# A change to a kernel

A Trainium2 kernel in raw Bass. Each change is traced through the code before it is run; then its result is given, and at the end why.

## The inputs

From the reference program:

~~~python
kernel_name = 'mk_adj_ffn_d1_adj_r2_02df37'
~~~

The reference program's inputs, by name, type and shape:

~~~text
x: float32 [128, 128, 256]
adj: float32 [128, 128, 128]
L0_gnn_Wv: float32 [256, 256]
L0_gnn_bv: float32 [256]
L0_gnn_aw: float32 [512, 1]
L0_gnn_ab: float32 [1]
L0_gnn_Wk: float32 [3, 256, 256]
L0_gnn_bk: float32 [3, 256]
L0_ffn_switch_w: float32 [16, 256]
L0_ffn_switch_b: float32 [16]
L0_ffn_expert_w: float32 [16, 256, 256]
L0_ffn_expert_b: float32 [16, 256]
~~~

## The kernel

This version passes the check below. Parts that the changes do not touch are left out, as marked.

~~~python
from contextlib import ExitStack
import concourse.bass as bass
from concourse import mybir
P = 128
ALU = mybir.AluOpType
ACT = mybir.ActivationFunctionType
F32 = mybir.dt.float32
F32R = mybir.dt.float32r
BF16 = mybir.dt.bfloat16
U32 = mybir.dt.uint32
I32 = mybir.dt.int32
AX_X = mybir.AxisListType.X
# ... lines 13 to 16 left out
BODY = 16
G = 4
FILL_AT = 1
NOWHERE = 1.0e6
LAG_X1 = 2
# ... lines 22 to 27 left out
FIRST_STEP = 4
LAG_TILE = 16
LOADED = 16
def graph_then_experts(nc, x, adj, WvT, bv, aw, ab, Wk, bk, swT, sb_, ewT, eb, out):
    B, N, D = x.shape
    KT = D // P
    E = swT.shape[1]
# ... lines 35 to 40 left out
    ROW = D + 4
    NMR, RSTD, PROB, TOKEN = D, D + 1, D + 2, D + 3
# ... lines 43 to 45 left out
    RB, RI, RY = 4, 8, 8
    EPP = 2
    NB = BODY // G
    NG = B // G
    WOVEN = B + 1 - FIRST_STEP * G - LAG_TILE
    STEPPED = (NG - FIRST_STEP) * G
    LASTS = 2 * E - 1
# ... lines 53 to 59 stand in the diff
        def psum(name):
            return ctx.enter_context(nc.psum_tensor(name, [P, 512], F32))
        def sem(name):
            return ctx.enter_context(nc.semaphore(name))
        ps_z0 = [psum("ps_z0a"), psum("ps_z0b")]
        ps_z12 = [psum("ps_z12a"), psum("ps_z12b")]
        ps_xt = psum("ps_xt")
        ps_t = psum("ps_t")
        ps_lg = [psum("ps_lga"), psum("ps_lgb")]
        ps_set = ps_lg[1]
        ps_log, ps_tile = ps_lg
        ps_bx = [*ps_z12, ps_tile]
        ps_by = ps_z0
        ident = sb("ident", [P, P])
# ... lines 74 to 80 stand in the diff
        lent = sb("lent", [P, RY, D])
        wvt = lent[:, 4:4 + KT, :]
        awt = sb("awt", [P, 2, KT])
        bvt = sb("bvt", [P, KT])
        bvb = lent[:, 6, :].rearrange("p (t m) -> p t m", t=KT)
        abt = sb("abt", [P, 1])
# ... lines 87 to 91 left out
        w12h = sb("w12h", [P, KT, 2 * D], F32R)
        w12l = sb("w12l", [P, KT, 2 * D], F32R)
        lent_w = sb("lent_w", [P, KT * W0C])
        w0r = lent_w[:].rearrange("p (t d) -> p t d", t=KT)
        w0h = sb("w0h", [P, KT, W0C], F32R)
        w0l = sb("w0l", [P, KT, W0C], F32R)
# ... lines 98 to 108 stand in the diff
        xin = sb("xin", [P, BODY, D])
        ain = sb("ain", [P, BODY, N])
        rows = sb("rows", [P, BODY, ROW])
        rin = sb("rin", [P, RI, ROW])
        od = sb("od", [P, 2 * G, D])
        st1 = sb("st1", [P, 2, 6])
# ... lines 115 to 120 left out
        xth = sb("xth", [P, RB, D], F32R)
        xtl = sb("xtl", [P, RB, D], F32R)
# ... lines 123 to 157 left out
        tab_row = sb("tab_row", [P, NT], U32)
        tab_exp = sb("tab_exp", [P, NT], U32)
# ... lines 160 to 181 left out
        d_w12 = sem("d_w12")
        d_w0 = sem("d_w0")
        d_bk = sem("d_bk")
        d_r = sem("d_r")
        s_w12l = sem("s_w12l")
        s_w0l = sem("s_w0l")
# ... lines 188 to 196 stand in the diff
        d_fill = sem("d_fill")
        d_scat = [sem(f"d_scat{q}") for q in range(NB)]
        d_out = [sem(f"d_out{q}") for q in range(2)]
        s_fill = sem("s_fill")
        s_passed = sem("s_passed")
        s_pc = sem("s_pc")
# ... lines 203 to 228 left out
        s_x1 = sem("s_x1")
# ... lines 230 to 248 left out
        s_odw = sem("s_odw")
# ... lines 250 to 253 left out
        s_tab = sem("s_tab")
        d_row = [sem(f"d_row{r}") for r in range(RI)]
# ... lines 256 to 259 left out
        b_y = sem("b_y")
# ... lines 261 to 272 left out
        def valid(it, rel):
            return not isinstance(it, int) or 0 <= it * BODY + rel < B
        def ge(eng, s, value):
            if not isinstance(value, int) or value > 0:
                eng.wait_ge(s, value)
        def alone(eng):
            eng.sem_inc(s_passed, 1)
# ... lines 280 to 285 left out
        def step_of(i):
            return min(i // G, STEPPED // G) + 1
# ... lines 288 to 290 left out
        IT, G30, G31 = PASSES - 1, BODY - 2 * G, BODY - G
        OUT_LEFT = B - LAG_OUT + 1
        fill = rin[:, RI - 1, :]
        ewh_f = ewh[:].rearrange("p e t f -> p (e t f)")
        ewl_f = ewl[:].rearrange("p e t f -> p (e t f)")
# ... lines 296 to 305 left out
        def _(sp):
# ... lines 307 to 309 left out
            def load(c, q):
                sp.dma_start(xin[:, q * G:(q + 1) * G, :], xd[c]).then_inc(d_x[q], 16)
                sp.dma_start(ain[:, q * G:(q + 1) * G, :], ad[c]).then_inc(d_a[q], 16)
            def load_expert(e):
                if e >= EPP:
                    sp.wait_ge(s_ewl, (e - EPP + 1) * KT)
                sp.dma_start(ewr[:, e % EPP], ewT[e].rearrange("(t p) f -> p t f", p=P)).then_inc(d_ew[e % EPP], 16)
            sp.dma_start(xin[:, 0:G, :], xd[0]).then_inc(d_x[0], 16)
            sp.dma_start(wvt, WvT.rearrange("(t p) d -> p t d", p=P)).then_inc(d_v, 16)
            sp.dma_start(awt[:], aw.rearrange("p (h t) -> p h t", h=2)).then_inc(d_v, 16)
            sp.dma_start(bvt[:], bv).then_inc(d_v, 16)
            sp.dma_start(abt[:], ab.rearrange("(a o) -> a o", a=1).to_broadcast([P, 1])).then_inc(d_v, 16)
            sp.dma_start(xin[:, G:2 * G, :], xd[1]).then_inc(d_x[1], 16)
            sp.dma_start(ain[:, 0:G, :], ad[0]).then_inc(d_a[0], 16)
            sp.dma_start(swb[:], sb_.rearrange("(a o) -> a o", a=1).to_broadcast([P, E])).then_inc(d_r, 16)
# ... lines 325 to 343 stand in the diff
                sp.dma_start(outd[c], od[:, par * G:(par + 1) * G, :]).then_inc(d_out[par], 16)
            def load_tile(i):
                if i >= RI:
                    sp.wait_ge(b_fin, i - RI + 1)
                first = sp.value_load(tab_row[0:1, i:i + 1], min_val=0, max_val=TOP)
                sp.dma_start(rin[:, i % RI, :], rowbuf[bass.ds(first, P, E), :]).then_inc(d_row[i % RI], 16)
            def load_step(c):
                sp.wait_ge(d_scat[c % NB], 16 * G * (c // NB + 1))
                if c == FIRST_STEP:
                    sp.wait_ge(d_fill, 16)
                if c >= FIRST_STEP:
                    sp.wait_ge(s_tab, c - FIRST_STEP + 1)
                    for i in range((c - FIRST_STEP) * G, (c - FIRST_STEP + 1) * G):
                        load_tile(i)
            for c in range(NG + 1):
# ... lines 359 to 362 left out
                if 2 * c + 3 < E:
                    load_expert(2 * c + 3)
                if c + NB < NG:
                    sp.wait_ge(s_x1, (c + 1) * G)
                    load(c + NB, c % NB)
# ... lines 368 to 374 stand in the diff
            load_step(NG - 1)
            store(NG - 1)
            sp.wait_ge(s_tab, NG - FIRST_STEP + 1)
            for i in range(STEPPED, NT):
                load_tile(i)
            for par in range(2):
                sp.wait_ge(d_out[par], 16 * (B // G // 2))
            for r in range(RY):
                sp.wait_ge(b_sc[r], 16 * len(range(r, NT, RY)))
        @block.gpsimd
        def _(pool):
            pool.memset(fill, 0.0).then_inc(s_pc, 1)
            pool.wait_ge(s_pc, 1)
            pool.memset(rin[:, RI - 1, TOKEN:ROW], NOWHERE).then_inc(s_fill, 1)
            pool.memset(onesf[:], 1.0).then_inc(s_pc, 1)
            pool.memset(steps_bf[:], float(E)).then_inc(s_pc, 1)
# ... lines 391 to 399 stand in the diff
                               base=0, channel_multiplier=-1).then_inc(s_pc, 1)
            pool.iota(rev[:], pattern=[[0, G], [-1, E]], base=E, channel_multiplier=0,
                      allow_small_or_imprecise_dtypes=True).then_inc(s_pc, 1)
            pool.iota(pos[:, 1, G * E:(G + 1) * E], pattern=[[1, E]], base=0, channel_multiplier=0,
                      allow_small_or_imprecise_dtypes=True).then_inc(s_pc, 1)
            pool.iota(rows[:, 0:G, TOKEN], pattern=[[P, G]], base=0, channel_multiplier=1,
                      allow_small_or_imprecise_dtypes=True).then_inc(s_tok, 1)
            def slot_fn(it, k):
                g = k + LEAD_X0
                if valid(it, g):
                    q = g // G % 2
                    if g % G == 0:
                        pool.wait_ge(s_ve1, bat(it, g) + 1)
                        pool.tensor_tensor(r1[:, q, :], ve1[:, q, :], mhalf[:], ALU.pow).then_inc(s_r1, 1)
                        pool.wait_ge(s_r1, bat(it, g) + 1)
                    ge(pool, s_x0t, it * BODY + g - 1)
# ... lines 416 to 424 stand in the diff
                g = k - LAG_X1 - G
                if g % G == 0 and valid(it, g):
                    row_factors(it, g)
                g = k - LAG_OUT
                if valid(it, g):
                    if it * BODY + g == 0:
                        pool.wait_ge(d_fill, 16)
                        alone(pool)
# ... lines 433 to 435 left out
            def row_factors(it, g):
                r = g % BODY
                pool.wait_ge(s_ve2, bat(it, g) + 1)
                pool.tensor_tensor(rows[:, r:r + G, RSTD], ve2[:, g // G % 2, :], mhalf[:],
                                   ALU.pow).then_inc(s_r2, 1)
            def tokens(it, g):
                r = g % BODY
                pool.wait_ge(s_slot, bat(it, g) + 1)
                if bat(it, g) > 0:
                    pool.wait_ge(s_tok, bat(it, g))
                    alone(pool)
                    rp = (r - G) % BODY
                    pool.tensor_scalar(rows[:, r:r + G, TOKEN], rows[:, rp:rp + G, TOKEN],
                                       float(G * P), None, ALU.add).then_inc(s_tok, 1)
                pool.wait_ge(s_tok, bat(it, g) + 1)
                alone(pool)
            def row_scatter(it, g):
                r = g % BODY
                i = g // G % 2 * G + g % G
                pool.indirect_dma_start(
# ... lines 456 to 461 stand in the diff
                    if i == 0:
                        for b in range(c):
                            pool.wait_ge(d_out[b % 2], 16 * (b // 2 + 1))
                    pool.wait_ge(d_out[c % 2], 16 * (c // 2 + 1))
                pool.wait_ge(b_fin, i + 1)
                pool.indirect_dma_start(
                    out=out.rearrange("g n d -> (g n) d"),
                    out_offset=bass.IndirectOffsetOnAxis(ap=tok[:, i % RY:i % RY + 1], axis=0),
# ... lines 470 to 482 left out
            pool.memset(start[:], 0.0).then_inc(s_tk, 1)
            pool.memset(kept[:], 0.0).then_inc(s_tk, 1)
            pool.memset(step_u[:], 0.0).then_inc(s_tk, 1)
            pool.wait_ge(s_tk, 9)
            pool.iota(step_u[:, :, E - 1], pattern=[[TILE_U, LASTS]], base=TILE_U, channel_multiplier=0,
# ... lines 488 to 495 stand in the diff
            row_scatter(IT, G30)
            row_factors(IT, G31)
            for g in range(G30 + 1, G31):
                row_scatter(IT, g)
            tokens(IT, G31)
            for g in range(G31, BODY):
                row_scatter(IT, g)
            for i in range(WOVEN - 1, NT):
                scatter(i)
        @block.scalar
        def _(act):
# ... lines 507 to 509 left out
            act.wait_ge(s_pc, 2)
            act.activation(e1[:, 0, 0:1], onesf[:, 0:1], ACT.Exp)
            act.dma_start(w0r[:, :, 0:D], Wk[0].rearrange("(t p) d -> p t d", p=P)).then_inc(d_w0, 16)
            def slot_fn(it, k):
                g = k + LEAD_XT
                gx = k - LAG_XFT
                if it == 0 and k == FILL_AT:
                    act.wait_ge(s_fill, 1)
                    act.dma_start(rowbuf[0:E * P].rearrange("(p o) r -> p o r", o=E),
                                  fill.rearrange("p (o r) -> p o r", o=1).to_broadcast([P, E, ROW])).then_inc(d_fill, 16)
                if valid(it, g):
                    act.wait_ge(s_x0t, it * BODY + g + 1)
                    act.copy(xth[:, g % 2, :], ps_xt[:, 0:D]).then_inc(s_x0h, 1)
# ... lines 523 to 538 left out
                if valid(it, g):
                    act.wait_ge(s_st, it * BODY + g + 1)
                    ge(act, s_em, it * BODY + g - 1)
                    act.activation(e1[:, g % 2, :], ps_t[:, 0:P], ACT.Exp, bias=svs[:, g % 2, 1:2])
                    act.activation(e2[:, g % 2, :], ps_t[:, 0:P], ACT.Exp, bias=svs[:, g % 2, 2:3],
# ... lines 544 to 546 left out
                g = k - LAG_X1 - G + 1
                if g % G == 0 and valid(it, g):
                    row_moments(it, g)
                g = k + LEAD_STATS - G
                if g % G == 0 and valid(it, g):
# ... lines 552 to 554 left out
                    act.add(ve1[:, q, :], mv1[:, q * G:(q + 1) * G, 1], EPS).then_inc(s_ve1, 1)
# ... lines 556 to 559 left out
                if m is not None:
                    act.wait_ge(d_ew[m // KT % EPP], 16 * (m // KT // EPP + 1))
                    act.copy(piece(ewh_f, m), staged(m)).then_inc(s_ewh, 1)
# ... lines 563 to 568 left out
            def default_rows(it, g):
                b2 = g // G % 2
                j = g % G
                if j == 0:
                    act.wait_ge(s_slot, bat(it, g) + 1)
                    ge(act, d_out[b2], 16 * (bat(it, g) // 2))
                act.activation(od[:, b2 * G + j, :], rows[:, g % BODY, 0:D], ACT.Identity,
                               bias=oc[:, b2, j:j + 1], scale=oa[:, b2, j:j + 1]).then_inc(s_odw, 1)
            def row_moments(it, g):
                q = g // G % 2
                act.wait_ge(s_mv2, it * BODY + g + G)
                act.mul(nm2[:, q, :], mv2[:, q * G:(q + 1) * G, 0], -1.0)
                act.add(ve2[:, q, :], mv2[:, q * G:(q + 1) * G, 1], EPS).then_inc(s_ve2, 1)
# ... lines 582 to 584 left out
            def norm(i):
                act.wait_ge(d_row[i % RI], 16 * (i // RI + 1))
                ge(act, b_xt, before_in(i) + 1)
                if i == WOVEN:
                    act.wait_ge(s_x0t, B)
                act.activation(x0[:, xr(i), :], rin[:, i % RI, 0:D], ACT.Identity, bias=rin[:, i % RI, NMR:NMR + 1],
                               scale=rin[:, i % RI, RSTD:RSTD + 1]).then_inc(b_xf, 1)
            def high(i):
                act.wait_ge(b_xt, i + 1)
                src = ps_tile if i < WOVEN else ps_bx[i % 3]
                act.copy(xth[:, xr(i), :], src[:, 0:D]).then_inc(b_hi, 1)
            def tile(i):
                if i + 1 < NT:
                    high(i + 1)
                if i + 2 < NT:
# ... lines 600 to 610 left out
            row_moments(IT, G31)
# ... lines 612 to 615 left out
            for i in range(WOVEN, NT):
# ... lines 617 to 621 left out
        def _(dve):
# ... lines 623 to 627 left out
            def remainders():
                for kt in range(KT):
                    dve.wait_ge(s_wh, kt + 1)
                    dve.tensor_tensor(w12l[:, kt, :], w12r[:, kt, :], w12h[:, kt, :].bitcast(F32),
                                      ALU.subtract).then_inc(s_w12l, 1)
            def attention_columns():
# ... lines 634 to 638 left out
                link(dve.tensor_scalar(w0r[:, :, D + 2], w0r[:, :, D + 1], SLOPE, None, ALU.mult))
                link(dve.tensor_copy(w0h[:], w0r))
                dve.tensor_tensor(w0l[:], w0r, w0h[:].bitcast(F32), ALU.subtract).then_inc(s_w0l, 1)
                link(dve.tensor_tensor(csum[:, 0:1], cjs[:, 0:1], cjs[:, 1:2], ALU.add))
                link(dve.tensor_tensor(cvec[:, 1:2], csum[:, 0:1], abt[:], ALU.add))
                link(dve.tensor_scalar(cvec[:, 2:3], cvec[:, 1:2], SLOPE, None, ALU.mult))
            def hop_biases():
                dve.wait_ge(d_bk, 16)
# ... lines 647 to 659 stand in the diff
                def step(lag):
                    c, rest = divmod(it * BODY + k - lag, G)
                    return c if rest == 0 and FIRST_STEP <= c < NG - 1 else None
                counts, chooses = step(LAG_ROUTE + 3), step(LAG_ROUTE + 4)
                names, advances = step(LAG_ROUTE + 5), step(LAG_ROUTE + 6)
                gr = k - LAG_ROUTE
                gp = gr - 1
                routes = gr % G == 0 and valid(it, gr)
                places = gp % G == 0 and valid(it, gp)
                gf = gp - 1
                completes = gf % G == 0 and valid(it, gf)
                g = k - LAG_X1
                if valid(it, g):
                    biased_sum(it, g)
# ... lines 674 to 682 stand in the diff
                    sum_probs(it, gp)
                if completes:
                    norm_field(it, gf)
                g = k + LEAD_XT
                if valid(it, g):
                    dve.wait_ge(s_x0h, n(g))
                    if valid(it, k - LAG_XFT):
                        dve.wait_ge(s_xfe, n(k - LAG_XFT))
                    dve.tensor_tensor(xtl[:, g % 2, :], ps_xt[:, 0:D], xth[:, g % 2, :].bitcast(F32),
                                      ALU.subtract).then_inc(s_x0l, 1)
# ... lines 693 to 699 left out
                    advanced(advances)
                if it * BODY + k == 2:
                    centred()
                if routes:
                    add_bias(it, gr)
                if places:
# ... lines 706 to 714 stand in the diff
                    whole_tiles(counts)
                g = k
                if valid(it, g):
                    dve.wait_ge(s_z0, n(g))
                    dve.tensor_tensor(svs[:, g % 2, :], ps_z0[g % 2][:, D:W0C], cvec[:], ALU.add).then_inc(s_sv, 1)
                if counts is not None:
                    running(counts)
                if chooses is not None:
                    tile_rows(chooses)
                if names is not None:
                    reached(names)
                if routes:
# ... lines 727 to 735 stand in the diff
                if counts is not None:
                    starts(counts)
                    passed(counts)
                if names is not None:
                    limits(names)
# ... lines 741 to 749 left out
                i = woven(it, k)
                if i is not None:
                    low(i)
                m = piece_at(it, k)
                if m is not None:
# ... lines 755 to 760 stand in the diff
                    first_candidate(it, gr)
                g = k
                c = g % 2
                if valid(it, g):
                    dve.wait_ge(s_e, n(g))
# ... lines 766 to 770 left out
                if valid(it, g):
                    dve.wait_ge(s_em, n(g))
                    if g % G == 0:
                        dve.wait_ge(d_a[g // G], 16 * it + 16)
                    dve.tensor_tensor_reduce(al[:, c, :], ain[:, g % BODY, :], em[:, c, :], 1.0, ROW_EPS,
# ... lines 776 to 781 stand in the diff
                if places:
                    own_rows(it, gp)
# ... lines 784 to 790 stand in the diff
                dve.bn_stats(st1[:, g % 2, :], xin[:, g % BODY, :]).then_inc(s_st1, 1)
            def input_moments(it, g):
                dve.wait_ge(s_st1, it * BODY + g + 1)
                alone(dve)
                dve.bn_aggr(mv1[:, g % (2 * G), :], st1[:, g % 2, :]).then_inc(s_mv1, 1)
# ... lines 796 to 812 stand in the diff
            def row_moments(it, g):
                dve.wait_ge(s_st2, it * BODY + g + 1)
                alone(dve)
                dve.bn_aggr(mv2[:, g % (2 * G), :], st2[:, g % 2, :]).then_inc(s_mv2, 1)
            NRO = 11
            def over_experts(v):
                return v.rearrange("p (g o) -> p g o", o=1).to_broadcast([P, G, E])
            def per_expert(v):
                return v.rearrange("p (g e) -> p g e", e=E)
            def centred():
                dve.wait_ge(s_sws, 1)
                dve.scalar_tensor_tensor(
                    swc[:], ps_log[:, 2 * G * E:2 * G * E + E].rearrange("p (o e) -> p o e", o=1)
                    .to_broadcast([P, KT, E]), -1.0 / D, sw[:], ALU.mult, ALU.add).then_inc(s_swc, 1)
            def scaled_logits(it, g):
# ... lines 828 to 831 left out
                dve.tensor_tensor(lg[:], per_expert(ps_log[:, g // G % 2 * G * E:(g // G % 2 + 1) * G * E]),
                                  over_experts(rows[:, r:r + G, RSTD]), ALU.mult).then_inc(s_lgr, 1)
            def add_bias(it, g):
# ... lines 835 to 838 left out
                dve.tensor_tensor(lg[:], lg[:], swb[:].rearrange("p (o e) -> p o e", o=1).to_broadcast([P, G, E]),
                                  ALU.add).then_inc(s_lgb, 1)
# ... lines 841 to 843 left out
            def differences(it, g):
                dve.wait_ge(s_ro, bat(it, g) * NRO + 1)
                dve.tensor_tensor(df[:], lg[:], over_experts(mx[:]), ALU.subtract).then_inc(s_df, 1)
            def candidates(it, g):
                dve.wait_ge(s_df, bat(it, g) + 1)
                dve.scalar_tensor_tensor(wr[:], df[:], 0.0, rev[:], ALU.is_equal, ALU.mult).then_inc(s_ro, 1)
# ... lines 850 to 855 left out
            def sum_probs(it, g):
                dve.wait_ge(s_ex, bat(it, g) + 1)
                dve.tensor_reduce(sx[:], ex[:], AX_X, ALU.add).then_inc(s_ro, 1)
            def probability(it, g):
                r = g % BODY
                dve.wait_ge(s_ro, bat(it, g) * NRO + 4)
                dve.reciprocal(rows[:, r:r + G, PROB], sx[:]).then_inc(s_ro, 1)
            def positions(it, g):
                b2 = g // G % 2
                dve.wait_ge(s_pre, bat(it, g) + 1)
                if not isinstance(it, int) or g + it * BODY > 0:
                    dve.wait_ge(s_pos, bat(it, g))
                dve.tensor_tensor(
                    per_expert(pos[:, b2, :]), per_expert(ps_t[:, 2 * P:2 * P + (G + 1) * E]),
                    pos[:, 1 - b2, G * E:(G + 1) * E].rearrange("p (o e) -> p o e", o=1)
                    .to_broadcast([P, G + 1, E]), ALU.add).then_inc(s_pos, 1)
            def own_positions(it, g):
# ... lines 873 to 875 left out
                dve.tensor_tensor(sel[:], oh[:, b2], per_expert(pos[:, b2, 0:G * E]), ALU.mult).then_inc(s_ro, 1)
            def own_rows(it, g):
                dve.wait_ge(s_ro, bat(it, g) * NRO + 6)
                dve.tensor_reduce(slot[:], sel[:], AX_X, ALU.add).then_inc(s_ro, 1)
            def fields(it, g):
                r = g % BODY
                return bat(it, g), g // G % 2, r, rows[:, r:r + G, :]
            def norm_field(it, g):
                b, b2, r, f = fields(it, g)
                dve.wait_ge(s_r2, b + 1)
                dve.tensor_tensor(f[:, :, NMR], nm2[:, b2, :], f[:, :, RSTD], ALU.mult).then_inc(s_ro, 1)
            def dropped(it, g):
                b, b2, r, f = fields(it, g)
                dve.wait_ge(s_ro, b * NRO + 7)
                dve.tensor_scalar(far[:], slot[:], float(E * CAP), NOWHERE, ALU.is_ge, ALU.mult).then_inc(s_ro, 1)
                dve.tensor_tensor(pr[:], f[:, :, PROB], f[:, :, RSTD], ALU.mult).then_inc(s_ro, 1)
            def default_factors(it, g):
                b, b2, r, f = fields(it, g)
                ge(dve, s_odw, it * BODY + g - G)
                dve.wait_ge(s_ro, b * NRO + 8)
                dve.tensor_tensor(oc[:, b2, :], f[:, :, PROB], f[:, :, NMR], ALU.mult).then_inc(s_ro, 1)
                dve.wait_ge(s_ro, b * NRO + 10)
                dve.tensor_scalar(oa[:, b2, :], pr[:], 1.0, None, ALU.add)
            def row_of_token(it, g):
                b, b2, r, f = fields(it, g)
                ge(dve, d_scat[(r // G - 2) % NB], it * 16 * G + 16 * G * ((g // G - 2) // NB + 1))
                dve.scalar_tensor_tensor(idx[:, b2 * G:(b2 + 1) * G], far[:], float(E * P), slot[:], ALU.add,
                                         ALU.add).then_inc(s_slot, 1)
            NPK = 12
            def by_tile(v, n):
                return v.rearrange("p (t o) -> p t o", o=1).to_broadcast([P, n, E])
            def by_expert(v, n):
                return v.rearrange("p (o e) -> p o e", o=1).to_broadcast([P, n, E])
# ... lines 909 to 912 left out
            def backlog(c):
# ... lines 914 to 918 left out
                dve.scalar_tensor_tensor(left[:], count_of(c), float(TOP), done[:], ALU.min,
                                         ALU.subtract).then_inc(s_pick, 1)
# ... lines 921 to 923 left out
            def running(c):
                after(c, 2)
                dve.tensor_tensor_scan(upto[:], ones_e[:], full[:], 0.0, ALU.mult, ALU.add).then_inc(s_pick, 1)
            def starts(c):
                after(c, 3)
                dve.tensor_tensor(start[:, 0:E], done[:], upto[:, 0:E], ALU.subtract).then_inc(s_pick, 1)
# ... lines 930 to 932 left out
            def rises(c):
                after(c, 4)
                dve.tensor_tensor(rise[:], start[:, 0:E], start[:, 1:1 + E], ALU.subtract).then_inc(s_pick, 1)
            def steps(c):
                after(c, 6)
                dve.tensor_tensor(pick[:, 0:G, :], step_u[:, 0:G, :], by_expert(rise[:], G),
                                  ALU.add).then_inc(s_pick, 1)
            def picked(c):
                after(c, 7)
                dve.tensor_tensor(pick[:, 0:G, :], pick[:, 0:G, :], past[:, 0:G, :], ALU.mult).then_inc(s_pick, 1)
            def tile_rows(c):
                after(c, 8)
                i = (c - FIRST_STEP) * G
                with nc.allow_low_precision(reason="whole numbers, summed in float32 and below 2**24"):
                    dve.tensor_reduce(tab_row[:, i:i + G], pick[:, 0:G, :], AX_X, ALU.add).then_inc(s_pick, 1)
            def tile_experts(c):
                after(c, 9)
                i = (c - FIRST_STEP) * G
                dve.tensor_scalar(tab_exp[:, i:i + G], tab_row[:, i:i + G], E - 1, None,
                                  ALU.bitwise_and).then_inc(s_tab, 1)
            def reached(c):
                dve.scalar_tensor_tensor(want[:], start[:, 0:E], float(G * TILE_U), done[:], ALU.add,
                                         ALU.max).then_inc(s_pick, 1)
            def limits(c):
                dve.tensor_tensor(have[:], full[:, 1:1 + E], done[:], ALU.add).then_inc(s_pick, 1)
# ... lines 958 to 974 left out
            def last_tiles(turn):
# ... lines 976 to 979 left out
                if turn == 0:
                    after(NG, 0)
                    link(1, dve.scalar_tensor_tensor(left[:], count, float(TOP), done[:], ALU.min, ALU.subtract))
                    link(2, dve.tensor_scalar(left[:], left[:], float(TILE_U - E), None, ALU.add))
                    link(3, dve.tensor_scalar(full[:, 1:1 + E], left[:], -TILE_U, None, ALU.bitwise_and))
                    link(4, dve.tensor_tensor_scan(upto[:], ones_e[:], full[:], 0.0, ALU.mult, ALU.add))
                if turn == 1:
                    link(5, dve.tensor_tensor(start[:, 0:E], done[:], upto[:, 0:E], ALU.subtract))
                    link(6, dve.tensor_tensor(rise[:], start[:, 0:E], start[:, 1:1 + E], ALU.subtract))
                    link(7, dve.tensor_tensor(past, by_expert(upto[:, 1:1 + E], LASTS), by_tile(nth[:], LASTS),
                                              ALU.is_gt))
                if turn == 2:
                    link(8, dve.tensor_tensor(pick, step_u[:], by_expert(rise[:], LASTS), ALU.add))
                    link(9, dve.tensor_tensor(pick, pick, past, ALU.mult))
                if turn == 3:
                    link(10, dve.tensor_reduce(base[:], pick, AX_X, ALU.add))
                    link(11, dve.tensor_tensor(kept[:, 0:E], count, most[:], ALU.min))
                    link(12, dve.tensor_tensor(fall[:], kept[:, 0:E], kept[:, 1:1 + E], ALU.subtract))
                if turn == 4:
                    link(13, dve.tensor_tensor(pick, past, by_expert(fall[:], LASTS), ALU.mult))
                    link(14, dve.tensor_reduce(stop[:], pick, AX_X, ALU.add))
                if turn == 5:
                    link(15, dve.tensor_tensor(tab_row[:, STEPPED:NT], base[:], stop[:], ALU.min))
                    link(16, dve.tensor_tensor(over[:], base[:], stop[:], ALU.subtract))
# ... lines 1004 to 1018 stand in the diff
                else:
                    dve.tensor_tensor(tok[:, c:c + 1], rin[:, r, TOKEN:ROW], mask[:, i - STEPPED:i - STEPPED + 1],
                                      ALU.max)
                dve.scalar_tensor_tensor(yo[:, c, :], src, rin[:, r, PROB:PROB + 1],
                                         rin[:, r, 0:D], ALU.mult, ALU.add).then_inc(b_fin, 1)
            def tile(i):
# ... lines 1025 to 1031 stand in the diff
            for t in range(KT):
                link(dve.tensor_scalar(bvb[:, t, :], onesf[:], bvt[:, t:t + 1], None, ALU.mult))
            remainders()
            for k in range(-LEAD_STATS + G + 1, 0):
                slot_fn(0, k)
            attention_columns()
# ... lines 1038 to 1042 left out
            hop_biases()
            phase_a(dve, slot_fn, 1, 1)
            c = NG - 2
            norm_field(IT, G30)
            dropped(IT, G30)
            default_factors(IT, G30)
# ... lines 1049 to 1055 stand in the diff
            backlog(c)
            whole_tiles(c)
            running(c)
            low(WOVEN)
            starts(c)
            passed(c)
# ... lines 1062 to 1088 left out
            for i in range(WOVEN + 2, NT):
# ... lines 1090 to 1093 left out
        def _(pe):
# ... lines 1095 to 1099 left out
            def product(psum_out, part, lhs_h, lhs_l, rhs_h, rhs_l, start=False, stop=False):
                return pe.matmul(psum_out, lhs_l if part == 2 else lhs_h, rhs_l if part == 1 else rhs_h,
                                 start=start, stop=stop, skip_group_check=True)
            PARTS = [(part, t) for part in range(3) for t in range(KT)]
            def slot_fn(it, k):
# ... lines 1105 to 1107 left out
                def times_w(psum_out, w_h, w_l, steps, stop):
                    for part, t in steps:
                        ts = slice(t * P, (t + 1) * P)
                        mm = product(psum_out, part, xth[:, c, ts], xtl[:, c, ts], w_h[:, t, :], w_l[:, t, :],
                                     start=(part == 0 and t == 0), stop=stop and (part, t) == PARTS[-1])
                    return mm
# ... lines 1114 to 1121 left out
                if valid(it, g):
                    pe.wait_ge(s_x0, n(g))
                    for t in range(KT):
                        mm = pe.transpose(ps_xt[:, t * P:(t + 1) * P], x0[:, g % 2, t * P:(t + 1) * P], ident[:])
                    mm.then_inc(s_x0t, 1)
                if valid(it, k):
# ... lines 1128 to 1132 left out
                    times_w(ps_z12[c][:], w12h, w12l, PARTS[:3], False)
# ... lines 1134 to 1141 left out
                if valid(it, k):
                    if valid(it, k - 2):
                        pe.wait_ge(s_hb, n(k - 2))
                    if it * BODY + k == 0:
                        pe.wait_ge(s_w0l, 1)
                    times_w(ps_z0[c][:, 0:W0C], w0h, w0l, PARTS, True).then_inc(s_z0, 1)
                if valid(it, g):
                    pe.wait_ge(s_tte, n(g))
                    pe.wait_ge(s_z2, n(g))
                    pe.matmul(ps_z12[d][:, D:2 * D], tt[:, d, :], z2[:, d, :], start=False, stop=True,
                              skip_group_check=True).then_inc(s_tz2, 1)
# ... lines 1153 to 1158 left out
                if valid(it, k):
                    if it * BODY + k == 0:
                        pe.wait_ge(s_w12l, KT)
                    times_w(ps_z12[c][:], w12h, w12l, PARTS[3:4], False)
                    pe.wait_ge(s_sv, n(k))
                    pe.transpose(ps_t[:, 0:P], svs[:, c, 0:1].to_broadcast([P, P]), ident[:]).then_inc(s_st, 1)
                    times_w(ps_z12[c][:], w12h, w12l, PARTS[4:], True).then_inc(s_z12, 1)
                if valid(it, gx):
                    logits(it, gx)
                if valid(it, g):
                    pe.wait_ge(s_z1, n(g))
                    pe.matmul(ps_z0[d][:, 0:D], tt[:, d, :], z1[:, d, :], start=False, stop=True,
                              skip_group_check=True).then_inc(s_tz1, 1)
                if it * BODY + k == 1:
                    pe.wait_ge(d_r, 32)
                    for t in range(KT):
                        mm = pe.matmul(ps_log[:, 2 * G * E:2 * G * E + E], onesf[:], sw[:, t, :],
                                       start=(t == 0), stop=(t == KT - 1))
                    mm.then_inc(s_sws, 1)
# ... lines 1178 to 1182 left out
            def turned_rows(it, g):
                ge(pe, s_xfe, it * BODY + g)
                pe.wait_ge(s_x1, it * BODY + g + 1)
                for t in range(KT):
                    mm = pe.transpose(ps_xt[:, D + t * P:D + (t + 1) * P], rows[:, g % BODY, t * P:(t + 1) * P],
                                      ident[:])
                mm.then_inc(s_xft, 1)
            def logits(it, g):
# ... lines 1191 to 1195 left out
                if j == 0:
                    ge(pe, s_lgr, bat(it, g))
                for t in range(KT):
                    mm = pe.matmul(ps_log[:, (b2 * G + j) * E:(b2 * G + j + 1) * E], xft[:, t * P:(t + 1) * P],
                                   swc[:, t, :], start=(t == 0), stop=(t == KT - 1), skip_group_check=True)
                if j == G - 1:
                    mm.then_inc(s_log, 1)
            def counts(it, g, alone_in_bank):
# ... lines 1204 to 1208 left out
                for sh in range(1, G + 1):
                    pe.matmul(ps_t[:, o + sh * E:o + (G + 1) * E], steps_bf[:], ohf[:, 0:(G + 1 - sh) * E],
                              start=(sh == 1), stop=False, skip_group_check=True)
                pe.matmul(ps_t[:, o:o + G * E], before_bf[:], ohf, start=False, stop=True,
                          skip_group_check=True).then_inc(s_pre, 1)
            def turn(i):
                if i < WOVEN:
                    ge(pe, b_fin, i)
# ... lines 1217 to 1224 left out
                for t in range(KT):
                    mm = pe.transpose(dst[:, t * P:(t + 1) * P], x0[:, xr(i), t * P:(t + 1) * P], ident[:])
                mm.then_inc(b_xt, 1)
            at = {}
            def experts_of(i, m):
                pe.wait_ge(s_tab, step_of(i))
                _, at_i = nc.values_load_multi_w_load_instructions(
                    tab_exp[0:1, i:i + m], [mybir.EngineType.PE], min_val=0, max_val=E - 1)
                for j in range(m):
# ... lines 1234 to 1240 stand in the diff
                if i >= WOVEN + 2:
                    pe.wait_ge(b_fin, i - 1)
                if i < WOVEN:
                    experts_of(i, 1)
                e = at.pop(i)
                pe.wait_ge(b_lo, i + 1)
                y = ps_tile[:, D:2 * D] if i < WOVEN else ps_by[i % 2][:, 0:D]
                c = xr(i)
# ... lines 1249 to 1258 stand in the diff
                    experts_of(i + 1, G)
                if i + 1 >= STEPPED and (i + 1 - STEPPED) % LOADED == 0:
                    experts_of(i + 1, min(LOADED, NT - i - 1))
                if i + 2 < NT:
                    turn(i + 2)
            slot_fn(0, -LEAD_XT)
            pe.wait_ge(s_vc, KT)
            for t in range(KT):
                mm = pe.matmul(ps_set[:, 2 * KT:2 * KT + 2], bvb[:, t, :], awt[:, :, t],
                               start=(t == 0), stop=(t == KT - 1))
            mm.then_inc(s_pe0, 1)
# ... lines 1270 to 1272 left out
            experts_of(WOVEN, G - WOVEN % G)
# ... lines 1274 to 1279 left out
            for i in range(WOVEN + 2, NT):
                tile(i)
def kernel(x, adj, L0_gnn_Wv, L0_gnn_bv, L0_gnn_aw, L0_gnn_ab, L0_gnn_Wk, L0_gnn_bk, L0_ffn_switch_w,
# ... lines 1283 to 1287 left out
    ins = {
# ... lines 1289 to 1291 left out
        "ewT": np.transpose(L0_ffn_expert_w, (0, 2, 1)), "eb": L0_ffn_expert_b,
# ... lines 1293 to 1295 left out
    for name, a in ins.items():
        a = np.ascontiguousarray(a)
        arrays[f"in_{name}"] = a
        args.append(nc.dram_tensor(f"in_{name}", a.shape, mybir.dt.from_np(a.dtype), kind="ExternalInput").ap())
    out = nc.dram_tensor("out_0", list(x.shape), mybir.dt.float32, kind="ExternalOutput").ap()
# ... lines 1301 to 1303 left out
~~~

## The check

Each version is built for the chip and then run in the instruction-level simulator with its race detector on. The run must end, and the outputs must be finite and agree with the reference within bounds. A version can fail by a data race, a semaphore race, a deadlock, NaN or inf, wrong values, a read of memory that it has not written, or a refusal by the build. The simulator fills memory that was never written with NaN and refuses most reads of bytes that still belong to an earlier tile.

## Change 1, to the kernel above

~~~diff
--- before.py
+++ after.py
@@ -53,7 +53,6 @@
     NT = STEPPED + LASTS
     assert N == P and Wk.shape[0] == 3 and B % BODY == 0 and G == 4
     rowbuf = nc.dram_tensor("rowbuf", [ROWS, ROW], F32, kind="Internal").ap()
-    parts = nc.dram_tensor("parts", [2, E, D], F32R, kind="Internal").ap()
     with ExitStack() as ctx:
         def sb(name, shape, dt=F32):
             return ctx.enter_context(nc.sbuf_tensor(name, shape, dt))
@@ -74,7 +73,6 @@
         onesf = sb("onesf", [P, P])
         steps_bf = sb("steps_bf", [P, P], BF16)
         before_bf = sb("before_bf", [P, P], BF16)
-        two_ones = sb("two_ones", [P, P], F32R)
         rev = sb("rev", [P, G, E])
         swb = sb("swb", [P, E])
         sw = sb("sw", [P, KT, E])
@@ -98,11 +96,10 @@
         lent_b = sb("lent_b", [P, 3 * D])
         bkr = lent_b[:].rearrange("p (k d) -> p k d", k=3)
         bias = sb("bias", [P, D])
+        below = sb("below", [P, D])
         hb = sb("hb", [P, 2, D])
-        ebr = sb("ebr", [E, D])
-        ebh = sb("ebh", [E, D], F32R)
-        ebl = sb("ebl", [E, D], F32R)
-        ebp = sb("ebp", [P, E * D], F32R)
+        xb = sb("xb", [P, 2, D])
+        ebf = sb("ebf", [P, E * D])
         ewr = sb("ewr", [P, EPP, KT, D])
         ewh = sb("ewh", [P, E, KT, D], F32R)
         ewl = sb("ewl", [P, E, KT, D], F32R)
@@ -188,9 +185,9 @@
         s_bias = sem("s_bias")
         s_hb = sem("s_hb")
         d_eb = sem("d_eb")
-        d_ebp = sem("d_ebp")
-        s_eb = sem("s_eb")
-        s_ebz = sem("s_ebz")
+        s_below = sem("s_below")
+        s_xb = sem("s_xb")
+        b_row = sem("b_row")
         d_ew = [sem(f"d_ew{q}") for q in range(EPP)]
         d_x = [sem(f"d_x{q}") for q in range(NB)]
         d_a = [sem(f"d_a{q}") for q in range(NB)]
@@ -325,19 +322,10 @@
             sp.dma_start(sw[:], swT.rearrange("(t p) e -> p t e", p=P)).then_inc(d_r, 16)
             sp.dma_start(ain[:, G:2 * G, :], ad[1]).then_inc(d_a[1], 16)
             sp.dma_start(bkr, bk.rearrange("(a k) d -> a k d", a=1).to_broadcast([P, 3, D])).then_inc(d_bk, 16)
-            sp.dma_start(ebr[:], eb).then_inc(d_eb, 16)
             load_expert(0)
             for q in range(2, NB):
                 load(q, q)
             load_expert(1)
-            def load_biases():
-                sp.wait_ge(s_eb, 2)
-                sp.dma_start(parts[0].bitcast(F32), ebh[:].bitcast(F32)).then_inc(d_ebp, 16)
-                sp.dma_start(parts[1].bitcast(F32), ebl[:].bitcast(F32)).then_inc(d_ebp, 16)
-                sp.wait_ge(d_ebp, 32)
-                sp.wait_ge(s_ebz, 2)
-                sp.dma_start(ebp[0:2, :].bitcast(F32),
-                             parts.rearrange("r e d -> r (e d)").bitcast(F32)).then_inc(d_ebp, 16)
             def store(c):
                 sp.wait_ge(s_odw, (c + 1) * G)
                 par = c % 2
@@ -368,7 +356,7 @@
                 if 2 * c + 4 < E:
                     load_expert(2 * c + 4)
                 if c == 1:
-                    load_biases()
+                    sp.dma_start(ebf[:], eb.rearrange("(a e) d -> a (e d)", a=1).to_broadcast([P, E * D])).then_inc(d_eb, 16)
                 if c >= 2:
                     store(c - 2)
             load_step(NG - 2)
@@ -391,9 +379,7 @@
             pool.memset(mhalf[:], -0.5).then_inc(s_pc, 1)
             pool.memset(cvec[:], 0.0).then_inc(s_pc, 1)
             pool.memset(w0r[:, :, D:W0C], 0.0).then_inc(s_pc, 1)
-            pool.memset(two_ones[:].bitcast(F32), 0.0).then_inc(s_pc, 1)
-            pool.wait_ge(s_pc, 7)
-            pool.memset(two_ones[0:2, :].bitcast(F32), 1.0).then_inc(s_pc, 1)
+            pool.wait_ge(s_pc, 6)
             pool.affine_select(ident[:], onesf[:], pattern=[[1, P]], compare_op=ALU.is_equal, fill=0.0,
                                base=0, channel_multiplier=-1).then_inc(s_pc, 1)
             pool.affine_select(before_bf[:], steps_bf[:], pattern=[[1, P]], compare_op=ALU.is_gt, fill=0.0,
@@ -416,9 +402,12 @@
                     alone(pool)
                     pool.tensor_scalar(x0[:, g % 2, :], xin[:, g % BODY, :], nm1[:, q, g % G:g % G + 1],
                                        r1[:, q, g % G:g % G + 1], ALU.add, ALU.mult).then_inc(s_x0, 1)
-                if it * BODY + k in (4, 5):
-                    half = (it * BODY + k - 4) * E * D // 2
-                    pool.memset(ebp[:, half:half + E * D // 2].bitcast(F32), 0.0).then_inc(s_ebz, 1)
+                g = k - LAG_X1
+                if valid(it, g):
+                    residual(it, g)
+                g = k - LAG_X1 + 1
+                if valid(it, g):
+                    biased_input(it, g)
                 i = woven(it, k - 1)
                 if i is not None:
                     scatter(i)
@@ -456,6 +445,21 @@
                     out=rowbuf, out_offset=bass.IndirectOffsetOnAxis(ap=idx[:, i:i + 1], axis=0),
                     in_=rows[:, r, :], in_offset=None, bounds_check=last_row, oob_is_err=False,
                 ).then_inc(d_scat[r // G], 16)
+            def biased_input(it, g):
+                if it * BODY + g == 0:
+                    pool.wait_ge(s_bias, 2)
+                ge(pool, s_x1, it * BODY + g - 1)
+                alone(pool)
+                pool.tensor_tensor(xb[:, g % 2, :], xin[:, g % BODY, :], bias[:], ALU.add).then_inc(s_xb, 1)
+            def residual(it, g):
+                r = g % BODY
+                if g % G == 0:
+                    ge(pool, d_scat[r // G], it * 16 * G + 16 * G * (g // BODY))
+                    ge(pool, s_odw, it * BODY + g - BODY + G)
+                pool.wait_ge(s_hb, it * BODY + g + 1)
+                pool.wait_ge(s_xb, it * BODY + g + 1)
+                alone(pool)
+                pool.tensor_tensor(rows[:, r, 0:D], hb[:, g % 2, :], xb[:, g % 2, :], ALU.add).then_inc(s_x1, 1)
             def scatter(i):
                 c = min(i // G + FIRST_STEP, NG - 1)
                 if i % G == 0 and i <= STEPPED - G:
@@ -488,8 +492,9 @@
                       allow_small_or_imprecise_dtypes=True).then_inc(s_tk, 1)
             last_row = pool.to_reg(ROWS - 1)
             top_row = pool.to_reg(TOK - 1)
-            pool.wait_ge(s_pc, 12)
+            pool.wait_ge(s_pc, 10)
             phase_a(pool, slot_fn, -LEAD_X0, 1)
+            residual(IT, BODY - 1)
             for g in range(OUT_LEFT - IT * BODY, G30):
                 row_scatter(IT, g)
             tokens(IT, G30)
@@ -647,13 +652,8 @@
                 dve.tensor_tensor(bias[:], bkr[:, 0, :], bkr[:, 1, :], ALU.add).then_inc(s_bias, 1)
                 dve.wait_ge(s_bias, 1)
                 dve.tensor_tensor(bias[:], bias[:], bkr[:, 2, :], ALU.add).then_inc(s_bias, 1)
-            def expert_biases(it, k):
-                if isinstance(it, int) and it == 0 and k == 0:
-                    dve.wait_ge(d_eb, 16)
-                    dve.tensor_copy(ebh[:], ebr[:]).then_inc(s_eb, 1)
-                if isinstance(it, int) and it == 0 and k == 1:
-                    dve.wait_ge(s_eb, 1)
-                    dve.tensor_tensor(ebl[:], ebr[:], ebh[:].bitcast(F32), ALU.subtract).then_inc(s_eb, 1)
+                dve.wait_ge(s_bias, 2)
+                dve.tensor_scalar(below[:], bias[:], -1.0, None, ALU.mult).then_inc(s_below, 1)
             def slot_fn(it, k):
                 def n(rel):
                     return it * BODY + rel + 1
@@ -674,9 +674,6 @@
                 i = woven(it, k - 1)
                 if i is not None:
                     finish(i)
-                g = k - LAG_X1
-                if valid(it, g):
-                    residual(it, g)
                 if routes:
                     scaled_logits(it, gr)
                 if places:
@@ -706,9 +703,6 @@
                     probability(it, gp)
                 if completes:
                     dropped(it, gf)
-                g = k - LAG_X1
-                if valid(it, g):
-                    row_stats(it, g)
                 if routes:
                     top_logit(it, gr)
                 if counts is not None:
@@ -727,9 +721,6 @@
                     differences(it, gr)
                 if completes:
                     default_factors(it, gf)
-                g = k - LAG_X1
-                if valid(it, g):
-                    row_moments(it, g)
                 g = k + LEAD_STATS - 1
                 if valid(it, g) and not G <= it * BODY + g < LEAD_STATS - 1:
                     input_moments(it, g)
@@ -755,6 +746,9 @@
                     dve.wait_ge(s_ewh, m + 1)
                     dve.tensor_tensor(piece(ewl_f, m), staged(m), piece(ewh_f, m).bitcast(F32),
                                       ALU.subtract).then_inc(s_ewl, 1)
+                g = k - LAG_X1
+                if valid(it, g):
+                    row_stats(it, g)
                 if counts is not None:
                     steps(counts)
                 if routes:
@@ -776,6 +770,10 @@
                                              ALU.mult, ALU.add, rs[:, c:c + 1]).then_inc(s_al, 1)
                 if places:
                     own_positions(it, gp)
+                g = k - LAG_X1
+                if valid(it, g):
+                    row_moments(it, g)
+                g = k
                 if valid(it, g):
                     dve.wait_ge(s_al, n(g))
                     dve.reciprocal(ri[:, c:c + 1], rs[:, c:c + 1]).then_inc(s_ri, 1)
@@ -784,7 +782,6 @@
                 if valid(it, g):
                     dve.wait_ge(s_ri, n(g))
                     dve.tensor_scalar(tm[:, c, :], al[:, c, :], ri[:, c:c + 1], None, ALU.mult).then_inc(s_tm, 1)
-                expert_biases(it, k)
             def input_stats(it, g):
                 if g % G == 0:
                     dve.wait_ge(d_x[g % BODY // G], 16 * it + 16 * (g // BODY) + 16)
@@ -796,17 +793,9 @@
             def biased_sum(it, g):
                 dve.wait_ge(s_tz1, it * BODY + g + 1)
                 if it * BODY + g == 0:
-                    dve.wait_ge(s_bias, 2)
+                    dve.wait_ge(s_below, 1)
                 ge(dve, s_x1, it * BODY + g - 1)
-                dve.tensor_tensor(hb[:, g % 2, :], ps_z0[g % 2][:, 0:D], bias[:], ALU.add).then_inc(s_hb, 1)
-            def residual(it, g):
-                r = g % BODY
-                if g % G == 0:
-                    ge(dve, d_scat[r // G], it * 16 * G + 16 * G * (g // BODY))
-                    ge(dve, s_odw, it * BODY + g - BODY + G)
-                dve.wait_ge(s_hb, it * BODY + g + 1)
-                dve.scalar_tensor_tensor(rows[:, r, 0:D], hb[:, g % 2, :], 0.0, xin[:, r, :], ALU.max,
-                                         ALU.add).then_inc(s_x1, 1)
+                dve.tensor_tensor(hb[:, g % 2, :], ps_z0[g % 2][:, 0:D], below[:], ALU.max).then_inc(s_hb, 1)
             def row_stats(it, g):
                 dve.wait_ge(s_x1, it * BODY + g + 1)
                 dve.bn_stats(st2[:, g % 2, :], rows[:, g % BODY, 0:D]).then_inc(s_st2, 1)
@@ -1004,15 +993,31 @@
                     link(17, dve.tensor_scalar(mask[:], over[:], p16[:, 0:1], float(TOK), ALU.subtract, ALU.mult))
                     dve.tensor_scalar(tab_exp[:, STEPPED:NT], tab_row[:, STEPPED:NT], E - 1, None,
                                       ALU.bitwise_and).then_inc(s_tab, 1)
+            at = {}
+            def experts_of(i):
+                if i == 0:
+                    dve.wait_ge(d_eb, 16)
+                if i < STEPPED and i % G == 0 or i >= STEPPED and (i - STEPPED) % LOADED == 0:
+                    dve.wait_ge(s_tab, step_of(i))
+                    m = G if i < STEPPED else min(LOADED, NT - i)
+                    _, at_i = nc.values_load_multi_w_load_instructions(
+                        tab_exp[0:1, i:i + m], [mybir.EngineType.DVE], min_val=0, max_val=E - 1)
+                    for j in range(m):
+                        at[i + j] = at_i[j]
             def low(i):
                 dve.wait_ge(b_hi, i + 1)
                 src = ps_tile if i < WOVEN else ps_bx[i % 3]
                 dve.tensor_tensor(xtl[:, xr(i), :], src[:, 0:D], xth[:, xr(i), :].bitcast(F32),
                                   ALU.subtract).then_inc(b_lo, 1)
+                experts_of(i)
+                own = rin[:, i % RI, :]
+                dve.scalar_tensor_tensor(own[:, 0:D], ebf[:, bass.ds(at.pop(i) * D, D)], own[:, PROB:PROB + 1],
+                                         own[:, 0:D], ALU.mult, ALU.add).then_inc(b_row, 1)
             def finish(i):
                 c, r = i % RY, i % RI
                 src = ps_tile[:, D:2 * D] if i < WOVEN else ps_by[i % 2][:, 0:D]
                 dve.wait_ge(b_y, i + 1)
+                dve.wait_ge(b_row, i + 1)
                 ge(dve, b_sc[c], 16 * (i // RY))
                 if i < STEPPED:
                     dve.tensor_copy(tok[:, c:c + 1], rin[:, r, TOKEN:ROW])
@@ -1025,7 +1030,7 @@
                 if i + 1 < NT:
                     low(i + 1)
                 finish(i)
-            dve.wait_ge(s_pc, 12)
+            dve.wait_ge(s_pc, 10)
             for k in range(-LEAD_STATS, -LEAD_STATS + G + 1):
                 slot_fn(0, k)
             dve.wait_ge(d_v, 16 * 4)
@@ -1049,7 +1054,6 @@
             row_of_token(IT, G30)
             advanced(c - 1)
             biased_sum(IT, BODY - 1)
-            residual(IT, BODY - 1)
             row_stats(IT, BODY - 1)
             row_moments(IT, BODY - 1)
             finish(WOVEN - 1)
@@ -1234,7 +1238,6 @@
                     at[i + j] = at_i[j]
             def expert(i):
                 if i == 0:
-                    pe.wait_ge(d_ebp, 48)
                     pe.wait_ge(s_ewl, E * KT)
                 if i == WOVEN:
                     pe.wait_ge(s_hb, B)
@@ -1249,10 +1252,9 @@
                 for part, t in PARTS:
                     ts = slice(t * P, (t + 1) * P)
                     w = bass.ds(e * EW + t * D, D)
-                    product(y, part, xth[:, c, ts], xtl[:, c, ts], ewh_f[:, w], ewl_f[:, w],
-                            start=(part == 0 and t == 0))
-                pe.matmul(y, two_ones[:], ebp[:, bass.ds(e * D, D)], start=False, stop=True,
-                          skip_group_check=True).then_inc(b_y, 1)
+                    mm = product(y, part, xth[:, c, ts], xtl[:, c, ts], ewh_f[:, w], ewl_f[:, w],
+                                 start=(part == 0 and t == 0), stop=(part, t) == PARTS[-1])
+                mm.then_inc(b_y, 1)
             def tile(i):
                 expert(i)
                 if i + 1 < STEPPED and (i + 1) % G == 0:
~~~

### Trace

1. Hunks, in order.
- The `parts` DRAM tensor is removed. `two_ones`, `ebr`, `ebh`, `ebl` and `ebp` are removed, and `below`, `xb` and `ebf` are added.
- Semaphores `d_ebp`, `s_eb` and `s_ebz` go, and `s_below`, `s_xb` and `b_row` come.
- SP: the `ebr` load and `load_biases` go, and one broadcast DMA into `ebf` is issued at `c == 1`.
- Pool: the two `two_ones` memsets and the `ebp` memsets go, and the `s_pc` counts change. `residual` and `biased_input` are added, plus a tail `residual`.
- DVE: `below` is computed, `expert_biases` and `residual` go, and `row_stats` and `row_moments` move later in the slot. `biased_sum` becomes a max. `experts_of` and a bias add into `rin` enter `low`, and `finish` waits `b_row`.
- PE: the `d_ebp` wait and the bias matmul go, and the last product takes `stop` and `b_y`.

2. Arithmetic. Before, the row was max(z + b, 0) + x. Now `hb` = max(z, -b) and `xb` = x + b, and the sum is max(z + b, 0) + x. The expert row was prob·(y + eb) + row. Now `own` = eb·prob + row, and `finish` adds y·prob. Both are the same up to rounding.

3. Space. D = 256 fits the slices `D:2 * D` of a 512-column bank. `ebf` is as large as `ebp`. Removed per partition are 512 B and three rows of D floats, and added are three rows (`below`, and two in `xb`). The total does not grow.

4. `s_pc` counts. The increments are fill 1, onesf 2, steps_bf 3, mhalf 4, cvec 5, w0r 6, then ident 7, before_bf 8, rev 9, pos 10. `pool.wait_ge(s_pc, 6)` and the two waits for 10 agree. `act.wait_ge(s_pc, 2)` is unaffected.

5. Is `bias` ready on Pool? `biased_input` for g = 0 waits `s_bias` 2, and DVE waits the same 2 before `below`. `biased_sum` for g = 0 waits `s_below` 1. The writers of `s_bias` are two ordered DVE instructions. Closed.

6. The `xb` ring has two slots. At slot k Pool runs `residual(k-2)`, then `biased_input(k-1)`. For g = 2 the wait is `s_x1 >= 1`, so `residual(0)` has read slot 0. For g = 17 it is 16, so `residual(15)` is done. `residual(g)` waits `s_xb >= g+1`. The Trainium skill warns that consecutive Pool instructions are no barrier between Q7 cores, but waits on completion semaphores stand here and each core stays on its own partitions. Closed.

7. The `hb` ring: `biased_sum(g)` waits `s_x1 >= g-1`, which Pool now raises after reading `hb`. Only Pool raises `s_x1`. SP's reload of `xin` waits `s_x1 >= (c+1)*G`, and each of those increments follows its `s_xb`, so the new reader of `xin` is covered too.

8. `rows` reuse at g = 16. Pool waits `d_scat[0] >= 64` and `s_odw >= 4`, plus `s_hb >= 17`. DVE issues `row_stats(0)` long before that `hb`, and its moments feed `s_mv2`, `s_ve2` and `s_r2`, on which the row's scatter depends. PE's reads feed the routing that precedes the scatter. Pool issues those scatters itself at `k - LAG_OUT`. The scatter of row 3 must precede slot 18, so `LAG_OUT` must be below 15. That constant is left out.

9. Tail. Phase A ends at slot 16 of the last pass: `residual(14)` and `biased_input(15)` there, then `residual(IT, BODY - 1)` waits `s_hb` = B. DVE reaches that `biased_sum` after `row_of_token(IT, G30)`, which needs the scatters of rows 0 to 3. Pool issues those in phase A if `LAG_OUT + 3 <= 16`. Otherwise the new residual would stand ahead of them. The tail starts at 17 - `LAG_OUT`, and the constant is unseen, so a cycle is not shown.

10. `ebf`: the DMA has 128 partitions outermost on both sides, and the broadcast is on the source. `low(0)` waits `d_eb` 16 before the first read, and `d_eb` has this one increment left.

11. Registers on DVE. At i = 0, 4, 8 and so on, `experts_of` waits `s_tab` for i//4 + 1 and loads four entries; from STEPPED on it loads up to 16. Can DVE wait on its own later `s_tab`? `low(i)` first waits `b_hi`, which follows `d_row`, and SP issues that load only after the same `s_tab`. WOVEN = B - 31 is 1 modulo 4, so `low(WOVEN)` uses entries already loaded at WOVEN - 1. `at.pop(i)` finds each key once.

12. The in-place write to `rin`. ACT's `norm(i)` reads columns 0:D before `b_xf`; PE's transpose gives `b_xt`, and `high(i)` gives `b_hi`. `low(i)` waits `b_hi >= i+1`, so the original row has been normalised. `finish(i)` waits `b_row >= i+1`, and SP's reload waits `b_fin`. PROB and TOKEN stay untouched.

13. PE: `start` is on (0, 0) and `stop` on the last part, and the increment sits on the last product. All five other products accumulate over the same columns, since `start` comes once. The group closes without the bias matmul.

14. Does the moved `row_stats` close a cycle with Pool? It waits `s_x1` for `residual(k-2)`, which needs `hb(k-2)`, issued earlier in that DVE slot, and `xb` from the previous Pool slot. No printed wait of Pool ahead of it needs a later DVE instruction of slot k.

15. And with ACT? ACT's `row_moments` runs at k = 5, 9, ... and waits `s_mv2 >= k-1`, which is DVE's `row_moments(k-2)` of the same slot. DVE now reaches that only after `dve.wait_ge(s_ewh, m + 1)`, `s_e` and `s_em`. ACT's exponentials are printed ahead of its `row_moments`, so `s_e` is safe. But `act.copy(piece(ewh_f, m), staged(m))` is printed after it. If ACT's m at slot 5 equals DVE's `piece_at(it, k)`, each waits for the other. If ACT runs a slot ahead, nothing closes. The line setting ACT's m and the body of `piece_at` are left out.

16. The variable `g`: after the moved `row_stats` the line `g = k` follows, and the moved `row_moments` is followed by a new `g = k` before `s_al`. The indices hold.

17. Weighing. Every printed data path is ordered. The riskiest new access is the in-place add into `rin`, closed by `dve.wait_ge(b_hi, i + 1)` and the `b_row` wait. The one serious risk is the deadlock of step 15, with step 9 behind it, and both hang on unprinted lines. The forecast is a pass, with deadlock as the alternative.

Verdict before the run: it passes the check (chance of passing: 57 in 100).

### Result

The version passed the check.

## Why change 1 passed

A near version deadlocked:

~~~text
DeadlockException: Deadlock detected!
simulate(): machine quiescent with 32 timeline(s) still parked — deadlock:
  core 0 I-16335: parked on SemWait { wait: SyncWait { sync_type: semaphore, id: 153, ant_name: Some("s_tm"), wait_mode: sem_ge_imm, wait_value: Some(1), wait_reg: None }, receive_overhead_ns: 29 }
  core 0 I-2505: parked on SemWait { wait: SyncWait { sync_type: semaphore, id: 138, ant_name: Some("s_ve1"), wait_mode: sem_ge_imm, wait_value: Some(2), wait_reg: None }, receive_overhead_ns: 35 }
[cut]
~~~

From that version to this one:

~~~diff
--- before.py
+++ after.py
@@ -774,4 +774,5 @@
                 if valid(it, g):
                     row_moments(it, g)
+                g = k
                 if valid(it, g):
                     dve.wait_ge(s_al, n(g))
~~~

The change inserts `g = k - LAG_X1` for `row_moments(it, g)` in the middle of code that works on `g = k`. The blocks behind it, `dve.wait_ge(s_al, n(g))` with the reciprocal, and `dve.wait_ge(s_ri, n(g))` with the write of `tm`, take whatever `g` holds. The new `g = k` restores it. This rule comes from the code.

The near version lacks only that line. There `g` stays two behind, so `valid(it, g)` is false in slots 0 and 1 and nothing raises `s_tm`. The first `tm` would come at the end of slot 2. That slot's `biased_sum(it, g)` stands earlier on DVE and waits `s_tz1` for batch 0, a matmul on PE that reads `tt` and stands behind PE's wait on `s_tte`; `tt` is likely made from `tm`. The message fits: `s_tm` is parked at `wait_value: Some(1)`, likely on PE. The wait on `s_ve1` for 2 matches Pool's `pool.wait_ge(s_ve1, bat(it, g) + 1)` for the second group and is likely a consequence. The instruction ids do not name the engines.

With the line back, slot 0 produces batch 0's `tm`, and the run ends.

On a chip. No chip run of this version is shown, and a pass in the simulator leaves that open.

The trace in hindsight. The forecast was right. Step 16 decided it: "a new `g = k` before `s_al`" is the line whose absence deadlocked the near version, though the step did not follow what its absence would do and step 17 ranked the `rin` add as riskier. Steps 8, 9 and 15 rested on left-out lines (`LAG_OUT`, the source of ACT's `m`, the body of `piece_at`). The pass settles the deadlocks raised in steps 9 and 15, in the simulator only: the new waits close no cycle there. The recounted 10 for `s_pc`, 64 and 4 in step 8, and WOVEN = B - 31 hold.

To carry over. When a block with its own index is moved into the middle of a slot function that reuses one variable, check which value every later block reads, and whether the engine can reach a late increment without first passing a wait that depends on it.
